# A change to a kernel

A Trainium2 kernel in raw Bass. Each change is traced through the code before it is run; then its result is given, and at the end why.

## The inputs

From the reference program:

~~~python
kernel_name = 'mk_gnn_preln_d2_gnn_r32_069f83'
~~~

The reference program's inputs, by name, type and shape:

~~~text
x: float32 [3125, 256]
src: int32 [50000]
dst: int32 [50000]
edge_type_16: int32 [50000]
edge_weight1: float32 [50000, 1]
L0_gnn_W_pool: float32 [256, 256]
L0_gnn_b_pool: float32 [256]
L0_gnn_W_self: float32 [256, 256]
L0_gnn_b_self: float32 [256]
L0_gnn_W_neigh: float32 [256, 256]
L0_gnn_b_neigh: float32 [256]
L1_gnn_task_embedding: float32 [256]
L1_gnn_edge_emb: float32 [16, 256]
L1_gnn_msg_W: float32 [256, 256]
L1_gnn_msg_b: float32 [256]
L1_gnn_att_W1: float32 [1024, 256]
L1_gnn_att_b1: float32 [256]
L1_gnn_att_W2: float32 [256, 1]
L1_gnn_att_b2: float32 [1]
L1_gnn_edge_scale: float32 []
L1_gnn_ma_W1: float32 [256, 512]
L1_gnn_ma_b1: float32 [512]
L1_gnn_ma_W2: float32 [512, 512]
L1_gnn_ma_b2: float32 [512]
L1_gnn_up_W1: float32 [512, 256]
L1_gnn_up_b1: float32 [256]
L1_gnn_up_W2: float32 [256, 256]
L1_gnn_up_b2: float32 [256]
L1_gnn_ua_W1: float32 [256, 512]
L1_gnn_ua_b1: float32 [512]
L1_gnn_ua_W2: float32 [512, 512]
L1_gnn_ua_b2: float32 [512]
L1_gnn_ln_g: float32 [256]
L1_gnn_ln_b: float32 [256]
~~~

## The kernel

This version passes the check below. Parts that the changes do not touch are left out, as marked.

~~~python
import concourse.bass as bass
from concourse import mybir
from contextlib import ExitStack
from itertools import count
def gnn_two_layers(nc, A, out):
    fp32, bf16, i32 = mybir.dt.float32, mybir.dt.bfloat16, mybir.dt.int32
    ALU, ACT, AX = mybir.AluOpType, mybir.ActivationFunctionType, mybir.AxisListType
    P = 128
    N, D = A["x"].shape
    E = A["src"].shape[0]
    TY = A["L1_gnn_edge_emb"].shape[0]
    WIN = P - TY
    NT = -(-N // WIN)
    LAST = N - (NT - 1) * WIN
    GN = 4
    NG = NT // GN
    assert NG * GN == NT and D == 2 * P
# ... lines 18 to 52 left out
    def bc(ap2, m):
        p, n = ap2.shape
        return ap2.rearrange("p (a n) -> p a n", a=1).to_broadcast([p, m, n])
# ... lines 56 to 58 left out
    def prow(ap1, p):
        return ap1.rearrange("(a n) -> a n", a=1).to_broadcast([p, ap1.shape[0]])
    top = ExitStack()
    with top:
# ... lines 63 to 85 left out
        x3 = x[:, :].rearrange("p (t d) -> p t d", t=NT)
        edgef4 = edgef[:, :].rearrange("p (g f k) -> p g f k", g=NGR, f=4)
        def bank(b, n=1):
            return ps[:, b * 512:(b + n) * 512]
# ... lines 90 to 102 left out
        wsT = sbt("wsT", [P, 2 * D], fp32, chains)
        wraw = sbt("wraw", [P, 3 * 2 * D], fp32, chains)
        tri = sbt("tri", [WIN, WIN], fp32, chains)
        ones = sbt("ones", [P, P], fp32, chains)
        first_sems = []
        b1 = ExitStack()
        with b1:
            def s(name, shape, dt):
                return sbt(name, shape, dt, b1)
            def s2(name, shape, dt, n=2):
                return [sbt(f"{name}{r}", shape, dt, b1) for r in range(n)]
            def sem(name):
                first_sems.append(nc.alloc_semaphore(name))
# ... lines 116 to 121 stand in the diff
            st = s("st", [WIN, NT * 6], fp32)
            mv = s("mv", [WIN, NT * 2], fp32)
            ve = s("ve", [WIN, NT], fp32)
            sd = s("sd", [WIN, NT], fp32)
            rs = s("rs", [WIN, NT], fp32)
            nb = s("nb", [WIN, NT], fp32)
            st3 = st[:, :].rearrange("p (t c) -> p t c", t=NT)
            mv3 = mv[:, :].rearrange("p (t c) -> p t c", t=NT)
            hT = s2("hT", [P, GN * 2 * WIN], fp32)
            hpb = s2("hpb", [WIN, GN * D], fp32)
            hpo = s2("hpo", [WIN, GN * D], fp32)
            x_pad = sem("x_pad")
            pads_set = sem("pads_set")
# ... lines 135 to 140 stand in the diff
            io_read = sem("io_read")
            wT_ps = sem("wT_ps")
            wT_ready = sem("wT_ready")
            bn = sem("bn")
            var_ready = sem("var_ready")
            sd_ready = sem("sd_ready")
            rs_ready = sem("rs_ready")
            nb_ready = sem("nb_ready")
            h_ready = sem("h_ready")
            t_ready = sem("t_ready")
            hT_ready = sem("hT_ready")
            mm_ready = sem("mm_ready")
# ... lines 153 to 158 left out
            def load_x(eng, i):
                if i < NG - 1:
                    eng.dma_start(x3[:, i * GN:(i + 1) * GN, :],
                                  A["x"][i * GN * WIN:(i + 1) * GN * WIN, :].rearrange("(t p) d -> p t d", p=WIN)).then_inc(x_in[i], 16)
                else:
                    eng.dma_start(x3[:, i * GN:NT - 1, :],
                                  A["x"][i * GN * WIN:(NT - 1) * WIN, :].rearrange("(t p) d -> p t d", p=WIN)).then_inc(x_in[i], 16)
                    whole = LAST // 16 * 16
                    eng.wait_ge(x_pad, 1)
                    eng.dma_start(x3[0:whole, NT - 1, :], A["x"][(NT - 1) * WIN:(NT - 1) * WIN + whole, :]).then_inc(x_in[i], 16)
                    eng.dma_start(x3[whole:LAST, NT - 1, :], A["x"][(NT - 1) * WIN + whole:N, :]).then_inc(x_in[i], 16)
            def x_parts(i):
                return 16 if i < NG - 1 else 48
            @block.sync
            def _(eng):
                for i in range(0, NG, 2):
                    load_x(eng, i)
                eng.wait_ge(pads_set, 1)
                most = (P - 1) * CH
                w1 = A["edge_weight1"].rearrange("e o -> (e o)")
                for t, a in ((chain_src, A["src"]), (chain_w, w1), (chain_dst, A["dst"])):
                    rows_of = a[0:most].rearrange("(p e) -> p e", e=CH)
                    eng.dma_start(t[0:WIN, :], rows_of[0:WIN, :]).then_inc(chain_in, 16)
                    eng.dma_start(t[WIN:P - 1, :], rows_of[WIN:P - 1, :]).then_inc(chain_in, 16)
                    eng.dma_start(t[P - 1:P, 0:CL], a[most:E].rearrange("(p e) -> p e", p=1)).then_inc(chain_in, 16)
                rows_of = A["dst"][0:most].rearrange("(p e) -> p e", e=CH)
                with nc.allow_non_contiguous_dma(reason="one element of each run"):
# ... lines 186 to 191 stand in the diff
                                  hpo[i % 2][:, :].rearrange("p (k d) -> p k d", k=GN)).then_inc(hpo_out[i % 2], 16)
                eng.wait_ge(chain_in, 16 * 12)
                for r in range(2):
                    eng.wait_ge(hpo_out[r], 16 * len(range(r, NG, 2)))
            @block.scalar
            def _(eng):
                eng.dma_start(wraw[:, 0:2 * D].rearrange("p (o i) -> p o i", o=2),
                              A["L0_gnn_W_pool"].rearrange("(o p) i -> p o i", p=P)).then_inc(wp_in, 16)
                for i in range(1, NG, 2):
                    load_x(eng, i)
                eng.dma_start(bpool[:, :], prow(A["L0_gnn_b_pool"], WIN)).then_inc(bias_in, 16)
                eng.wait_ge(wT_ps, 1)
# ... lines 204 to 208 left out
                for i in range(NG + 2):
                    if i + 1 < NG:
                        root(i + 1)
                    if i < NG:
# ... lines 213 to 216 left out
                        ins.then_inc(h_ready, 1)
                    if 1 <= i <= NG:
# ... lines 219 to 222 left out
                        eng.activation(hT[(i - 1) % 2][:, :].rearrange("p (k c) -> p k c", k=GN), src, ACT.Copy).then_inc(hT_ready, 1)
                    if i >= 2:
                        o = i - 2
                        eng.wait_ge(evac, o + 1)
                        if o >= 2:
                            eng.wait_ge(hpo_out[o % 2], 16 * (o // 2))
                        eng.activation(hpo[o % 2][:, :], hpb[o % 2][:, :], ACT.Relu).then_inc(hpo_ready, 1)
            @block.gpsimd
            def _(eng):
                eng.memset(ident[:, :], 0.0).then_inc(id_set, 1)
                eng.wait_ge(id_set, 1)
                eng.affine_select(out=ident[:, :], in_=ident[:, :], compare_op=ALU.not_equal, fill=1.0,
# ... lines 235 to 240 stand in the diff
                eng.wait_ge(wp_in, 16)
                for kin in range(2):
                    for o in range(2):
                        ins = eng.transpose(bank(7)[:, kin * D + o * P:kin * D + o * P + P],
                                            wraw[:, o * D + kin * P:o * D + kin * P + P], ident[:, :])
                ins.then_inc(wT_ps, 1)
                for i in range(NG + 1):
                    if i < NG:
                        eng.wait_ge(h_ready, i + 1)
                        to = bank(2 * (i % 2), 2)
                        for k in range(GN):
                            for hf in range(2):
                                at = (i * GN + k) * D + hf * P
                                ins = eng.transpose(to[:, k * 256 + hf * WIN:k * 256 + (hf + 1) * WIN],
                                                    up[0:WIN, at:at + P], ident[0:WIN, 0:WIN])
                        ins.then_inc(t_ready, 1)
                    if i >= 1:
# ... lines 258 to 263 left out
                        for k in range(GN):
                            for hf in range(2):
                                ins = eng.matmul(bank(4 + 2 * (o % 2), 2)[0:WIN, k * D:(k + 1) * D],
                                                 hT[o % 2][:, (k * 2 + hf) * WIN:(k * 2 + hf + 1) * WIN],
# ... lines 268 to 270 left out
            def _(eng):
# ... lines 272 to 277 left out
                eng.memset(ones[:, :], 1.0)
# ... lines 279 to 305 left out
                for i in range(NG + 2):
                    if i + 1 < NG:
                        stats(i + 1)
                    if i < NG:
                        scales(i)
                    if i >= 2:
# ... lines 312 to 317 left out
                        eng.tensor_tensor(hpb[o % 2][:, :].rearrange("p (k d) -> p k d", k=GN),
                                          bank(4 + 2 * (o % 2), 2)[0:WIN, :].rearrange("p (k d) -> p k d", k=GN),
                                          bc(bpool[:, :], GN), ALU.add).then_inc(evac, 1)
# ... lines 321 to 325 left out
        def over_groups(eng, step, ring, lag, ahead=0, back=4):
# ... lines 327 to 342 left out
        with b2:
            def s(name, shape, dt):
                return sbt(name, shape, dt, b2)
# ... lines 346 to 348 left out
            def sem2(name):
                second_sems.append(nc.alloc_semaphore(name))
                return second_sems[-1]
# ... lines 352 to 368 left out
            win_hot = s2("win_hot", [P, BJ * NT], bf16)
            cnt_n = s("cnt_n", [WIN, NT], fp32)
            end_f = s("end_f", [WIN, NT], fp32)
            end_z = s("end_z", [WIN, NT], fp32)
            end_t = s("end_t", [WIN, NT], fp32)
            end_0 = s("end_0", [WIN, NT], fp32)
            end_i = s("end_i", [WIN, NT], i32)
            keep = s("keep", [WIN, NT], fp32)
            tied_b = s("tied_b", [P, WIN], fp32)
            tied_w = s("tied_w", [P, NT], fp32)
            tied = up[:, 2560:2560 + NT * WIN]
            link = s("link", [P, P], fp32)
# ... lines 381 to 387 stand in the diff
            nat_f = acc[0:ER, 5 * ROW:7 * ROW]
            same = acc[0:ER, 7 * ROW:8 * ROW]
            blk = acc[0:ER, 8 * ROW:13 * ROW]
            junk = acc[:, 13 * ROW:14 * ROW]
            blk4 = blk.rearrange("p (b f e) -> p b f e", f=FLD, e=BLK)
            padb = s("padb", [1, FLD * BLK], fp32)
            cnt = s("cnt", [ER, NT + 1], fp32)
            j_i = s("j_i", [NGR, SG], i32)
            r_i = s("r_i", [NGR, SG * RB], i32)
            jf = s("jf", [NGR, SG], fp32)
            rf = s("rf", [NGR, SG * RB], fp32)
            s_f = s("s_f", [NGR, NT + 1], fp32)
# ... lines 400 to 443 left out
            tied_ready = sem2("tied_ready")
            link_set = sem2("link_set")
            link_out = sem2("link_out")
            link_in = sem2("link_in")
            turned = sem2("turned")
            ran = sem2("ran")
            unturned = sem2("unturned")
            carried = sem2("carried")
            ngot = [sem2(f"ngot{r}") for r in range(2)]
            chosen = sem2("chosen")
            merged = sem2("merged")
            n_turned = sem2("n_turned")
# ... lines 456 to 463 stand in the diff
            hT_ready = sem2("hT_ready2")
            mm_ready = sem2("mm_ready2")
            x_added = sem2("x_added")
            pads_set = sem2("pads_set2")
            edges_in = sem2("edges_in")
            blk_ready = sem2("blk_ready")
            blk_out = sem2("blk_out")
            cnt_ready = sem2("cnt_ready")
            starts_ready = sem2("starts_ready")
            want_ready = sem2("want_ready")
            want_out = sem2("want_out")
            want_in = sem2("want_in")
# ... lines 476 to 480 left out
            flds_ready = sem2("flds_ready")
            cols_ready = sem2("cols_ready")
            cols_taken = sem2("cols_taken")
            task_in = sem2("task_in")
            params_in = sem2("params_in")
            vec_ready = sem2("vec_ready")
            vec_taken = sem2("vec_taken")
            gain_ready = sem2("gain_ready")
            rows_in = sem2("rows_in")
            late_in = sem2("late_in")
            attw_in = sem2("attw_in")
            tps = sem2("tps")
# ... lines 493 to 502 stand in the diff
                return gath[j // GJ % RINGG][:, j % GJ * D:(j % GJ + 1) * D]
            def in_batch(q):
                return min(BJ, CH - q * BJ)
            def cols_in(eng, t, name, sem):
                with nc.allow_non_contiguous_dma(reason="vectors of a few hundred elements as columns"):
                    eng.dma_start(t, A[name].rearrange("(k p) -> p k", p=P)).then_inc(sem, 16)
            def rows_of(eng, t, name, sem):
                eng.dma_start(t.rearrange("p (k n) -> p k n", n=A[name].shape[1]),
                              A[name].rearrange("(k p) n -> p k n", p=P)).then_inc(sem, 16)
            @block.sync
            def _(eng):
# ... lines 514 to 521 stand in the diff
                    to = nat_ii[:, f * ROW:(f + 1) * ROW]
                    eng.dma_start(to[0:main, :], A[name][skip:skip + main * ROW].rearrange("(p e) -> p e", e=ROW)).then_inc(edges_in, 16)
                    for r in range(main, ER):
                        n = min(ROW, E - skip - r * ROW)
                        eng.dma_start(to[r:r + 1, 0:n], A[name][skip + r * ROW:skip + r * ROW + n].rearrange("(p e) -> p e", p=1)).then_inc(edges_in, 16)
                w1 = A["edge_weight1"].rearrange("e o -> (e o)")
                eng.dma_start(nat_w[0:main, :], w1[0:main * ROW].rearrange("(p e) -> p e", e=ROW)).then_inc(edges_in, 16)
                for r in range(main, ER):
                    n = min(ROW, E - r * ROW)
                    eng.dma_start(nat_w[r:r + 1, 0:n], w1[r * ROW:r * ROW + n].rearrange("(p e) -> p e", p=1)).then_inc(edges_in, 16)
                eng.wait_ge(link_set, 1)
                eng.dma_start(link_d.rearrange("(p o) -> p o", o=1), edge[:, 6:7]).then_inc(link_out, 16)
# ... lines 534 to 536 left out
                    cols_in(eng, t, name, task_in)
                for q in range(NHJ):
                    j0, j1 = q * HJ, min(CH, (q + 1) * HJ)
                    eng.wait_ge(stepped, j1)
                    eng.dma_start(hist_d[0:P * CH, :].rearrange("(p j) f -> p (j f)", p=P)[:, j0 * D:j1 * D],
                                  hist[q % RINGH][:, 0:(j1 - j0) * D]).then_inc(saved[q % RINGH], 16)
                    if q == 2:
                        eng.wait_ge(link_out, 32)
                        eng.dma_start(link[:, :], prow(link_d, P)).then_inc(link_in, 16)
                        rows_of(eng, attw[:, :], "L1_gnn_att_W1", attw_in)
                        rows_of(eng, upw1[:, :], "L1_gnn_up_W1", attw_in)
                    if q == 3:
                        eng.wait_ge(blk_ready, 2)
                        eng.dma_start(blocks_d[0:NB, :].rearrange("(p b) f -> p (b f)", p=ER), blk).then_inc(blk_out, 16)
                        eng.dma_start(blocks_d[NB:NB + 1, :], padb[:, :]).then_inc(blk_out, 16)
                    if q == 8:
                        eng.wait_ge(want_ready, 1)
                        eng.dma_start(want_d[0:SLOTS * RB].rearrange("(p c) -> p c", p=NGR), want_i[:, :]).then_inc(want_out, 16)
                        eng.dma_start(want_d[SLOTS * RB:RC * P].rearrange("(p c) -> p c", p=1), want_pad[:, :]).then_inc(want_out, 16)
                        eng.dma_start(win_d.rearrange("(p c) -> p c", p=NGR), w_i[:, :]).then_inc(want_out, 16)
                    if q == 9:
                        eng.wait_ge(want_out, 48)
# ... lines 559 to 565 stand in the diff
                        eng.dma_start(ab1, prow(A["L1_gnn_att_b1"], TY)).then_inc(rows_in, 16)
                        eng.dma_start(upb1, prow(A["L1_gnn_up_b1"], WIN)).then_inc(rows_in, 16)
                    if q == 12:
                        rows_of(eng, upw2[:, :], "L1_gnn_up_W2", late_in)
# ... lines 570 to 580 stand in the diff
                        first = (SG * RB - 1) * FLD * BLK + 1 * BLK + BLK - 1
                        with nc.allow_non_contiguous_dma(reason="one element of each group"):
# ... lines 583 to 593 stand in the diff
                            rows_of(eng, t, name, task_in)
                eng.wait_ge(late_in, 64)
            @block.gpsimd
            def _(eng):
                numbers = sorted(old.num for old in first_sems)
                assert numbers == list(range(numbers[0], numbers[-1] + 1))
                eng.sem_clear(range(numbers[0], numbers[-1] + 1))
                for q in range(NGJ):
                    if q >= RINGG:
                        eng.wait_ge(stepped, (q - RINGG + 1) * GJ)
                    for j in range(q * GJ, min(CH, (q + 1) * GJ)):
                        eng.indirect_dma_start(row_at(j), None, hp_d[:, :],
                                               bass.IndirectOffsetOnAxis(ap=chain_src[:, j:j + 1], axis=0)).then_inc(got[q % RINGG], 16)
                    if q == 0:
                        eng.iota(j_i[:, :], [[1, SG]], base=0, channel_multiplier=SG).then_inc(io_set2, 1)
                        eng.iota(r_i[:, :], [[0, SG], [1, RB]], base=0, channel_multiplier=0).then_inc(io_set2, 1)
                    if q == 29:
                        eng.wait_ge(want_in, 32)
                        eng.wait_ge(blk_out, 32)
                        for c in range(RC):
                            eng.indirect_dma_start(recs[:, c * FLD * BLK:(c + 1) * FLD * BLK], None, blocks_d[:, :],
                                                   bass.IndirectOffsetOnAxis(ap=want[:, c:c + 1], axis=0)).then_inc(recs_in, 16)
                for r in range(RINGH):
                    eng.wait_ge(saved[r], 16 * len(range(r, NHJ, RINGH)))
                eng.wait_ge(link_out, 32)
                eng.wait_ge(ends_out, 1)
                for i in range(NG):
                    if i >= 2:
                        eng.wait_ge(n_turned, i - 1)
                    for k in range(GN):
                        t = i * GN + k
                        eng.indirect_dma_start(ngb[i % 2][:, k * D:(k + 1) * D], None, hist_d[:, :],
                                               bass.IndirectOffsetOnAxis(ap=end_i[:, t:t + 1], axis=0)).then_inc(ngot[i % 2], 16)
            @block.scalar
            def _(eng):
# ... lines 629 to 640 left out
                for j in range(CH):
# ... lines 642 to 645 left out
                    if j == 3:
                        for n, w in enumerate((wsT, wn)):
                            eng.wait_ge(wT_ps, n + 1)
                            eng.activation(w[:, :], bank(n), ACT.Copy).then_inc(wT_ready, 1)
                    if j >= X0 and (j - X0) % XS == 0 and (j - X0) // XS < NG:
                        i = (j - X0) // XS
# ... lines 652 to 655 left out
                        eng.activation(hT[i % 2][:, :].rearrange("p (k c) -> p k c", k=GN), src, ACT.Copy).then_inc(hT_ready, 1)
                    if j == J_VEC:
                        first_layer(0, mab1)
                    if j == J_VEC + 2:
                        first_layer(1, uab1)
                    if j == J_VEC + 6:
                        second_layer(0, mab2)
                    if j == J_VEC + 8:
# ... lines 664 to 666 left out
                for i in range(NG):
# ... lines 668 to 671 left out
            def _(eng):
# ... lines 673 to 675 left out
                        for o in range(2):
                            ins = eng.transpose(bank(n)[:, kin * D + o * P:kin * D + o * P + P],
                                                wraw[:, ((n + 1) * 2 + o) * D + kin * P:((n + 1) * 2 + o) * D + kin * P + P], ident[:, :])
                    ins.then_inc(wT_ps, 1)
                for i in range(NG):
                    if i >= 1:
                        eng.wait_ge(hT_ready, i)
                    for k in range(GN):
                        for hf in range(2):
                            at = (i * GN + k) * D + hf * P
                            ins = eng.transpose(bank(4, 2)[:, k * 256 + hf * WIN:k * 256 + (hf + 1) * WIN],
                                                up[0:WIN, at:at + P], ident[0:WIN, 0:WIN])
# ... lines 688 to 703 stand in the diff
                def product(b, w, v, k_of):
                    for f in range(4):
                        for k in range(k_of):
                            ins = eng.matmul(bank(b)[:, f:f + 1], w[:, k * 2 * D + f * P:k * 2 * D + f * P + P],
                                             v[:, k:k + 1], start=k == 0, stop=k == k_of - 1)
                    ins.then_inc(vec_ready, 1)
                def task_products():
                    eng.wait_ge(task_in, 16 * 10)
                    product(4, maw1, task, 2)
                    product(5, uaw1, task, 2)
                    eng.wait_ge(vec_taken, 1)
                    product(6, maw2, v1[:, 0:4], 4)
# ... lines 716 to 754 left out
                def turn_fields():
                    eng.wait_ge(flds_ready, 1)
                    for f, b in enumerate((0, 1, 3, 4, 5)):
# ... lines 758 to 761 left out
                for q in range(NBJ):
                    j = B0 + q * BS
                    if j - BS < J_FLD + 4 <= j:
                        turn_fields()
                    if j - BS < J_FLD + 40 <= j:
                        eng.wait_ge(cols_taken, FLD)
                        turn_weights()
                    if j - BS < J_VEC <= j:
                        task_products()
                    if j - BS < J_VEC + 20 <= j:
                        type_rows()
                    if j - BS < J_VEC + 24 <= j:
                        message_weights()
                    if j - BS < J_VEC + 36 <= j:
# ... lines 776 to 783 left out
                eng.matmul(bank(1)[0:WIN, 0:NT], ones[0:WIN, 0:WIN], cnt_n[:, :], start=True, stop=True)
# ... lines 785 to 814 left out
                for i in range(NG):
                    if i + 1 < NG:
# ... lines 817 to 819 left out
            def _(eng):
# ... lines 821 to 852 left out
                                             scalar=smask[:, j:j + 1], in1=row_at(j), op0=ALU.add, op1=ALU.max).then_inc(stepped, 1)
                def set_pads():
                    n3 = nat_ii[:, :].rearrange("p (f e) -> p f e", f=4)
                    eng.memset(n3[:, 0:3:2, :], 0)
                    eng.memset(n3[:, 1:4:2, :], int(NPAD))
                    eng.memset(nat_w, 0.0).then_inc(pads_set, 1)
                    eng.memset(cnt[:, :], 0.0)
                    eng.memset(zero[:, :], 0.0)
                    eng.memset(end_0[:, :], 0.0)
                    eng.memset(padb[:, 0:BLK], 0.0)
                    eng.memset(padb[:, BLK:2 * BLK], NPAD)
                    eng.memset(padb[:, 2 * BLK:4 * BLK], 0.0)
# ... lines 865 to 873 stand in the diff
                        after(eng.tensor_copy(part_i[:, :], quo[:, :]))
                    if part == 1:
                        after(eng.tensor_copy(quo[:, :], part_i[:, :]))
                        after(eng.scalar_tensor_tensor(out=low[:, :], in0=quo[:, :], scalar=float(-WIN), in1=own[:, :],
                                                       op0=ALU.mult, op1=ALU.add))
                    if part == 2:
                        after(eng.tensor_scalar(off[:, :], low[:, :], 0.0, None, ALU.is_lt))
                        after(eng.tensor_tensor(quo[:, :], quo[:, :], off[:, :], ALU.subtract))
                    if part == 3:
                        after(eng.tensor_scalar(off[:, :], low[:, :], float(WIN), None, ALU.is_ge))
                        after(eng.tensor_tensor(quo[:, :], quo[:, :], off[:, :], ALU.add))
                    if part == 4:
# ... lines 886 to 909 left out
                def slots(part):
                    if part == 0:
                        eng.wait_ge(io_set2, 2)
                        eng.tensor_copy(jf[:, :], j_i[:, :])
                        after(eng.tensor_copy(rf[:, :], r_i[:, :]))
                        eng.wait_ge(starts_ready, 1)
                        after(eng.tensor_copy(s_f[:, :], bank(3)[0:NGR, 0:NT + 1]))
                        after(eng.tensor_copy(s_i[:, :], s_f[:, :]))
                        after(eng.tensor_scalar(fb_i[:, :], s_i[:, :], BLK.bit_length() - 1, None, ALU.arith_shift_right))
                        after(eng.tensor_copy(fb[:, :], fb_i[:, :]))
                    if part == 1:
                        after(eng.scalar_tensor_tensor(out=nsl[:, :], in0=fb[:, 0:NT], scalar=float(-BLK), in1=s_f[:, 1:NT + 1],
                                                       op0=ALU.mult, op1=ALU.add))
                        after(eng.tensor_scalar(nsl_i[:, :], nsl[:, :], float(P - 1), None, ALU.add))
                        after(eng.tensor_scalar(nsl_i[:, :], nsl_i[:, :], P.bit_length() - 1, None, ALU.arith_shift_right))
                        after(eng.tensor_copy(nsl[:, :], nsl_i[:, :]))
                        after(eng.tensor_tensor_scan(cum[:, :], nsl[:, :], zero[:, :], 0.0, ALU.add, ALU.add))
                    if part == 2:
                        for k in range(SG):
                            eng.tensor_scalar(junk[0:NGR, k * NT:(k + 1) * NT], cum[:, :], jf[:, k:k + 1], 0.0, ALU.is_le, ALU.add,
                                              accum_out=wf[:, k:k + 1])
                            ins = eng.scalar_tensor_tensor(out=junk[0:NGR, 128 + k * NT:128 + (k + 1) * NT], in0=cum[:, :],
                                                           scalar=jf[:, k:k + 1], in1=nsl[:, :], op0=ALU.is_le, op1=ALU.mult,
                                                           accum_out=cp[:, k:k + 1])
                        after(ins)
                    if part == 3:
                        for k in range(SG):
                            ins = eng.scalar_tensor_tensor(out=junk[0:NGR, 256 + k * (NT + 1):256 + (k + 1) * (NT + 1)], in0=iof[0:NGR, 0:NT + 1],
                                                           scalar=wf[:, k:k + 1], in1=fb[:, :], op0=ALU.is_equal, op1=ALU.mult,
                                                           accum_out=sb0[:, k:k + 1])
                        eng.tensor_scalar(w0[:, :], wf[:, :], float(WIN), None, ALU.mult)
                        eng.tensor_copy(w_i[:, :], wf[:, :])
                        after(eng.tensor_tensor(cp[:, :], jf[:, :], cp[:, :], ALU.subtract))
                        after(eng.scalar_tensor_tensor(out=sb0[:, :], in0=cp[:, :], scalar=float(RB), in1=sb0[:, :],
                                                       op0=ALU.mult, op1=ALU.add))
                        after(eng.tensor_tensor(wantf[:, :].rearrange("p (k r) -> p k r", k=SG), bi(sb0[:, :], RB),
                                                rf[:, :].rearrange("p (k r) -> p k r", k=SG), ALU.add))
                        eng.tensor_scalar(want_i[:, :], wantf[:, :], float(NB), None, ALU.min).then_inc(want_ready, 1)
# ... lines 948 to 968 left out
                def take_field(f):
# ... lines 970 to 973 left out
                    else:
                        at = {3: 0, 4: 1, 2: 2, 1: 3}[f]
                        eng.tensor_copy(edgef4[:, :, at, :], src).then_inc(cols_taken, 1)
                def batch(q):
# ... lines 978 to 981 left out
                    eng.tensor_tensor(node_hot[r][:, 0:n * WIN].rearrange("p (k c) -> p k c", k=n), bc(iob[:, 0:WIN], n),
                                      bi(node_b[:, jj], WIN), ALU.is_equal)
                    eng.tensor_tensor(win_hot[r][:, 0:n * NT].rearrange("p (k c) -> p k c", k=n), bc(iob[:, 0:NT], n),
# ... lines 985 to 1035 left out
                        eng.tensor_scalar(keep[:, :], bank(3)[0:WIN, 0:NT], -1.0, NEG, ALU.add, ALU.mult)
                        after(eng.tensor_copy(end_t[:, :], bank(1)[0:WIN, 0:NT]))
                        after(eng.tensor_tensor_scan(end_f[:, :], end_t[:, :], end_0[:, :], 0.0, ALU.add, ALU.add))
                        after(eng.tensor_tensor(end_f[:, :], end_f[:, :], end_t[:, :], ALU.subtract))
                        after(eng.tensor_tensor(end_f[:, :], bank(0)[0:WIN, 0:NT], end_f[:, :], ALU.add))
                    if part == 2:
                        eng.tensor_scalar(end_z[:, :], cnt_n[:, :], 0.0, None, ALU.is_equal)
                        after(eng.tensor_scalar(end_t[:, :], end_f[:, :], -1.0, float(P * CH + 1), ALU.mult, ALU.add))
                        after(eng.tensor_tensor(end_t[:, :], end_t[:, :], end_z[:, :], ALU.mult))
                        after(eng.scalar_tensor_tensor(out=end_f[:, :], in0=end_f[:, :], scalar=-1.0, in1=end_t[:, :],
                                                       op0=ALU.add, op1=ALU.add))
                        eng.tensor_copy(end_i[:, :], end_f[:, :]).then_inc(ends_out, 1)
# ... lines 1048 to 1055 stand in the diff
                        tie()
                    if j == J_NAT:
# ... lines 1058 to 1065 stand in the diff
                    if j - J_CNT - NT - 3 in range(4):
                        slots(j - J_CNT - NT - 3)
                    if j - J_FLD in range(4):
                        slot_fields(j - J_FLD)
                    if j - J_FLD - 20 in range(FLD):
                        take_field(j - J_FLD - 20)
                    if j == J_VEC:
                        weights(0)
                    if j == J_VEC + 16:
                        weights(1)
                    if j - J_VEC - 28 in range(3):
                        weights(j - J_VEC - 26)
                    if j == J_VEC + 50:
                        weights(5)
                    if j >= B0 and (j - B0) % BS == 0 and (j - B0) // BS < NBJ:
                        batch((j - B0) // BS)
                    if j - B0 - NBJ * BS - 4 in (0, 8, 9):
                        ends((0, 8, 9).index(j - B0 - NBJ * BS - 4))
                    if j - B0 - NBJ * BS in range(NT):
                        t = j - B0 - NBJ * BS
# ... lines 1086 to 1093 left out
                for i in range(NG):
# ... lines 1095 to 1108 left out
        def has_tiles(i):
            return not isinstance(i, int) or 0 <= i < NG
        def over_tiles(eng, step, lag=1, ahead=0):
            step(0)
            with eng.Fori(0, NG - 1 - ahead) as i:
                step(i + 1)
            for i in range(NG - ahead, NG + lag):
                step(i)
        b3 = ExitStack()
        with b3:
            def s(name, shape, dt):
                return sbt(name, shape, dt, b3)
            def sem(name):
                return b3.enter_context(nc.semaphore(name))
# ... lines 1123 to 1130 left out
            hT = s("hT_b", [P, GN * 2 * WIN], fp32)
# ... lines 1132 to 1146 left out
            h_ready = sem("h_ready_b")
# ... lines 1148 to 1165 left out
            def _(eng):
                def step(i):
                    if has_tiles(i):
                        to = ph_d[bass.ds(i * (GN * WIN), GN * WIN), :].rearrange("(k p) d -> p k d", p=WIN)
                        eng.wait_ge(h_ready, i + 1)
# ... lines 1171 to 1175 left out
                eng.dma_start(qw3[WIN:P, :, :], bc(rpart, NT + 1)).then_inc(types_in, 16)
                over_tiles(eng, step, 0)
                eng.wait_ge(types_in, 16)
                eng.wait_ge(h_stored, 16 * NG)
                eng.wait_ge(p_stored, 16 * NG)
            @block.tensor
            def _(eng):
                def step(i):
                    if has_tiles(i - 1):
                        eng.wait_ge(h_ready, i)
# ... lines 1186 to 1199 left out
                    if has_tiles(i - 1):
                        wait(eng, u_out, i - 1)
                        wait(eng, q_res, i - 1)
                        for b, w in ((4, attw[:, 2 * D:4 * D]), (2, attw[:, 0:2 * D]), (6, upw1[:, 0:2 * D])):
                            for k in range(GN):
                                for hf in range(2):
                                    ins = eng.matmul(bank(b, 2)[0:WIN, k * D:(k + 1) * D],
                                                     hT[:, (k * 2 + hf) * WIN:(k * 2 + hf + 1) * WIN],
# ... lines 1208 to 1211 left out
            def _(eng):
                def step(i):
                    if has_tiles(i):
# ... lines 1215 to 1222 left out
                        ins.then_inc(h_ready, 1)
# ... lines 1224 to 1258 left out
            def _(eng):
                def step(i):
                    if has_tiles(i - 1):
                        eng.wait_ge(t_ready, i)
                        eng.sem_inc(hop_v, 1)
                        eng.tensor_copy(hT[:, :].rearrange("p (k c) -> p k c", k=GN),
# ... lines 1265 to 1297 left out
        with b4:
# ... lines 1299 to 1330 left out
            def _(eng):
                def step(g, r, n):
                    wait(eng, hot_ready, g - 1)
                    key_r = key[r % 2]
                    eng.dma_start(key_r[0:WIN, :], prow(node_row_d[bass.ds(g * GW, GW)], WIN)).then_inc(key_in[r % 2], 16)
                    eng.dma_start(key_r[WIN:P, :], prow(type_row_d[bass.ds(g * GW, GW)], TY)).then_inc(key_in[r % 2], 16)
# ... lines 1337 to 1350 left out
            def _(eng):
# ... lines 1352 to 1354 left out
                def step(g, r, n):
# ... lines 1356 to 1363 left out
                    if has(g - 1):
# ... lines 1365 to 1371 left out
                        for k in range(SG):
                            at = place[q][:, k * P:k * P + WIN]
                            ins = eng.activation(at, at, ACT.Copy, scale=logit[q][:, k:k + 1])
# ... lines 1375 to 1377 left out
            def _(eng):
                def step(g, r, n):
# ... lines 1380 to 1393 left out
                    if has(g - 2):
# ... lines 1395 to 1397 left out
                        for k in range(SG):
                            at = bank(4 + 2 * (r % 2), 2)[:, k * 256:(k + 1) * 256]
                            to = place[q % 3][:, k * P:k * P + WIN]
                            for hf in range(2):
                                eng.matmul(at[:, hf * WIN:(hf + 1) * WIN],
                                           gath[q][:, k * 2 * D + D + hf * P:k * 2 * D + D + hf * P + P], to, start=True, stop=True)
                            ins = eng.matmul(at[:, 2 * WIN:2 * WIN + TY], place[q % 3][:, k * P:(k + 1) * P],
# ... lines 1405 to 1408 left out
            def _(eng):
# ... lines 1410 to 1418 left out
                def step(g, r, n):
                    if has(g - 3):
                        w = windows(eng, g - 3)
                    if has(g):
# ... lines 1423 to 1427 left out
                        eng.tensor_tensor(types[r % 3][:, :].rearrange("p (k t) -> p k t", k=SG), bc(iof[:, 0:TY], SG),
                                          bi(edgef[:, bass.ds(e0, SG)], TY), ALU.is_equal)
                        eng.tensor_tensor(place[r % 3][:, :].rearrange("p (k t) -> p k t", k=SG)[:, :, 0:WIN], bc(iof[:, 0:WIN], SG),
# ... lines 1431 to 1451 left out
        with b5:
            def s(name, shape, dt):
                return sbt(name, shape, dt, b5)
            def sem(name):
                return b5.enter_context(nc.semaphore(name))
# ... lines 1457 to 1502 left out
            def _(eng):
                for t, name in ((upb2, "L1_gnn_up_b2"), (lng, "L1_gnn_ln_g"), (lnb, "L1_gnn_ln_b")):
                    eng.dma_start(t[:, :], prow(A[name], WIN)).then_inc(consts_in, 16)
# ... lines 1506 to 1512 left out
                def store(i):
                    eng.wait_ge(out_ready, i + 1)
                    eng.sem_inc(hop_s, 1)
                    eng.dma_start(out[bass.ds(i * (GN * WIN), GN * WIN), :].rearrange("(k p) d -> p k d", p=WIN),
                                  x3[:, bass.ds(i * GN, GN), :]).then_inc(stored, 16)
                with eng.Fori(0, NG - 1) as i:
                    store(i)
                eng.wait_ge(out_ready, NG)
                full = (NT - 1) * WIN
                eng.dma_start(out[(NG - 1) * GN * WIN:full, :].rearrange("(k p) d -> p k d", p=WIN),
                              x3[:, (NG - 1) * GN:NT - 1, :]).then_inc(stored, 16)
                eng.dma_start(out[full:N, :], x3[0:LAST, NT - 1, :]).then_inc(stored, 16)
                eng.wait_ge(stored, 16 * (NG + 1))
            @block.gpsimd
            def _(eng):
                eng.wait_ge(consts_in, 48)
                def add_c2(i):
                    ug = up[0:WIN, bass.ds(i * (GN * D), GN * D)].rearrange("p (k d) -> p k d", k=GN)
                    eng.tensor_tensor(ug, ug, bc(c2[:, :], GN), ALU.add).then_inc(uc_ready, 1)
                def step(i):
# ... lines 1533 to 1536 left out
                    eng.tensor_tensor(hg, hg, bc(upb2[:, :], GN), ALU.add).then_inc(hb_ready, 1)
                    xg = x3[:, bass.ds(i * GN, GN), :]
                    eng.tensor_tensor(xg, xg, bc(lnb[:, :], GN), ALU.add).then_inc(xb_ready, 1)
# ... lines 1540 to 1542 left out
            def _(eng):
                def step(i):
# ... lines 1545 to 1557 left out
                    if has_tiles(i):
                        wait(eng, u_ready, i)
                        eng.wait_ge(tt_out, i + 1)
                        for k in range(GN):
                            at = bank(2, 2)[0:WIN, k * D:(k + 1) * D]
                            for hf in range(2):
                                eng.matmul(at, sums[:, k * ACW1 + hf * WIN:k * ACW1 + (hf + 1) * WIN], mc[:, hf * D:(hf + 1) * D],
                                           start=hf == 0, stop=False)
                            ins = eng.matmul(at, tt[:, k * WIN:(k + 1) * WIN], em[:, :], start=False, stop=True)
# ... lines 1567 to 1611 left out
            def _(eng):
# ... lines 1613 to 1650 left out
                eng.wait_ge(bn, NG * 3)
# ... lines 1652 to 1657 left out
                def put(i):
# ... lines 1659 to 1662 left out
                    eng.tensor_tensor(yg3, yg3, bc(lng[:, :], GN), ALU.mult).then_inc(gained, 1)
# ... lines 1664 to 1669 left out
def kernel(**inputs):
# ... lines 1671 to 1681 left out
    for i, (shape, dtype) in enumerate(_OUTS):
# ... lines 1683 to 1687 left out
~~~

## The check

Each version is built for the chip and then run in the instruction-level simulator with its race detector on. The run must end, and the outputs must be finite and agree with the reference within bounds. A version can fail by a data race, a semaphore race, a deadlock, NaN or inf, wrong values, a read of memory that it has not written, or a refusal by the build. The simulator fills memory that was never written with NaN and refuses most reads of bytes that still belong to an earlier tile. The race detector takes semaphore waits and drains, with what follows from them, as order. Queue order serves between TensorE's matmuls and transposes, except in the row-tile case below; on another engine it does not order a compute instruction's write after an earlier compute instruction's read, whatever the distance. It also counts as data races, when nothing orders them, two engines on one PSUM bank and 32-partition quadrant, reads included; two matmuls from different row tiles of one tiling mode into one bank and quadrant; and two Pool instructions in which different Q7 cores both read or both write the same 16 partitions, the cores being counted from each operand's start partition. A wait on an engine's compute instruction covers its earlier compute instructions. Most reads of SBUF or PSUM bytes last written under another tensor's name are refused, padding included.

## Change 1, to the kernel above

~~~diff
--- before.py
+++ after.py
@@ -116,6 +116,8 @@
                 return first_sems[-1]
             wpT = s("wpT", [P, 2 * D], fp32)
             bpool = s("bpool", [WIN, D], fp32)
+            bself = s("bself", [WIN, D], fp32)
+            bneigh = s("bneigh", [WIN, D], fp32)
             io_i = s("io_i", [P, P], i32)
             pc_i = s("pc_i", [P, 1], i32)
             wrap = s("wrap", [P, 1], fp32)
@@ -135,6 +137,8 @@
             x_in = [sem(f"x_in{i}") for i in range(NG)]
             wp_in = sem("wp_in")
             bias_in = sem("bias_in")
+            sum_in = sem("sum_in")
+            bsum_ready = sem("bsum_ready")
             chain_in = sem("chain_in")
             io_set = sem("io_set")
             id_set = sem("id_set")
@@ -186,6 +190,8 @@
                     eng.dma_start(chain_next[0:P - 2, :], rows_of[1:P - 1, 0:1]).then_inc(chain_in, 16)
                     eng.dma_start(chain_next[P - 2:P - 1, :], A["dst"][most:most + 1].rearrange("(p e) -> p e", e=1)).then_inc(chain_in, 16)
                     eng.dma_start(chain_prev[1:P, :], rows_of[:, CH - 1:CH]).then_inc(chain_in, 16)
+                eng.dma_start(bself[:, :], prow(A["L0_gnn_b_self"], WIN)).then_inc(sum_in, 16)
+                eng.dma_start(bneigh[:, :], prow(A["L0_gnn_b_neigh"], WIN)).then_inc(sum_in, 16)
                 for i in range(NG):
                     eng.wait_ge(hpo_ready, i + 1)
                     eng.dma_start(hp_d[i * GN * WIN:(i + 1) * GN * WIN, :].rearrange("(k p) d -> p k d", p=WIN),
@@ -235,6 +241,13 @@
                                   base=0, pattern=[[-1, P]], channel_multiplier=1).then_inc(id_set, 1)
                 eng.iota(io_i[:, :], [[1, P]], base=0, channel_multiplier=0).then_inc(io_set, 1)
                 eng.iota(pc_i[:, :], [[0, 1]], base=0, channel_multiplier=1).then_inc(io_set, 1)
+                eng.wait_ge(sum_in, 32)
+                eng.tensor_tensor(bself[:, :], bself[:, :], bneigh[:, :], ALU.add).then_inc(bsum_ready, 1)
+                eng.wait_ge(bsum_ready, 1)
+                for i in range(NG):
+                    eng.wait_ge(h_ready, i + 1)
+                    g3 = x3[:, i * GN:(i + 1) * GN, :]
+                    eng.tensor_tensor(g3, g3, bc(bself[:, :], GN), ALU.add)
             @block.tensor
             def _(eng):
                 eng.wait_ge(id_set, 2)
@@ -381,7 +394,6 @@
             run = s("run", [P, 2 * (P + 1)], fp32)
             carry = s("carry", [P, D], fp32)
             ngb = [gath[r][0:WIN, :] for r in range(2)]
-            brow = s("brow", [1, 3 * D], fp32)
             hT = s2("hT_s", [P, GN * 2 * WIN], fp32)
             nat_ii = acc[0:ER, 0:4 * ROW].bitcast(i32)
             nat_w = acc[0:ER, 4 * ROW:5 * ROW]
@@ -456,8 +468,6 @@
             n_put = sem2("n_put")
             io_set2 = sem2("io_set2")
             w_in = sem2("w_in")
-            b_in = sem2("b_in")
-            bsum_ready = sem2("bsum_ready")
             wT_ps = sem2("wT_ps2")
             wT_ready = sem2("wT_ready2")
             t_ready = sem2("t_ready2")
@@ -493,10 +503,10 @@
             tv = sem2("tv")
             T_TASK, T_EMB, T_VW, T_MC = range(1, 5)
             block = b2.enter_context(nc.Block())
-            X0, XS = 6, 5
+            X0, XS = 6, 11
             B0, BS = 48, 6
-            J_NAT, J_CNT, J_FLD = 9, 15, 130
-            J_VEC = 240
+            J_NAT, J_CNT, J_FLD = 9, 15, 190
+            J_VEC = 268
             def state_at(j):
                 return hist[j // HJ % RINGH][:, j % HJ * D:(j % HJ + 1) * D]
             def row_at(j):
@@ -514,8 +524,6 @@
                 for n, name in ((1, "L0_gnn_W_self"), (2, "L0_gnn_W_neigh")):
                     eng.dma_start(wraw[:, n * 2 * D:(n + 1) * 2 * D].rearrange("p (o i) -> p o i", o=2),
                                   A[name].rearrange("(o p) i -> p o i", p=P)).then_inc(w_in, 16)
-                for n, name in enumerate(("L0_gnn_b_self", "L0_gnn_b_neigh")):
-                    eng.dma_start(brow[:, n * D:(n + 1) * D], prow(A[name], 1)).then_inc(b_in, 16)
                 eng.wait_ge(pads_set, 1)
                 main = ER // 16 * 16
                 for f, name, skip in ((1, "dst", 0), (3, "dst", 1), (0, "src", 0), (2, "edge_type_16", 0)):
@@ -559,7 +567,7 @@
                         with nc.allow_non_contiguous_dma(reason="a small table of indices turned over"):
                             eng.dma_start(want[:, :], want_d.rearrange("(c p) -> p c", p=P)).then_inc(want_in, 16)
                         eng.dma_start(wins[:, :], win_d.rearrange("(a c) -> a c", a=1)).then_inc(want_in, 16)
-                    if q == 10:
+                    if q == 13:
                         eng.wait_ge(x_added, NG)
                         eng.dma_start(emb, A["L1_gnn_edge_emb"]).then_inc(params_in, 16)
                         rows_of(eng, msgw, "L1_gnn_msg_W", params_in)
@@ -570,11 +578,11 @@
                         eng.dma_start(w2b[:, :], prow(A["L1_gnn_att_W2"].rearrange("d o -> (d o)"), P)).then_inc(late_in, 16)
                         eng.dma_start(b2c[:, :], prow(A["L1_gnn_att_b2"], P)).then_inc(late_in, 16)
                         eng.dma_start(esc[:, :], prow(A["L1_gnn_edge_scale"], P)).then_inc(late_in, 16)
-                    if q == 14:
+                    if q == 16:
                         eng.wait_ge(recs_in, 16 * RC)
                         eng.dma_start(rec_d.rearrange("(c p) f -> p c f", p=P),
                                       recs.rearrange("p (c f) -> p c f", c=RC)).then_inc(recs_out, 16)
-                    if q == 15:
+                    if q == 17:
                         eng.wait_ge(recs_out, 16)
                         eng.dma_start(nat, rec_d[0:SLOTS * RB, :].rearrange("(g b) f -> g (b f)", g=NGR)).then_inc(nat_in, 16)
                         flat = rec_d.rearrange("r f -> (r f)")
@@ -583,11 +591,11 @@
                             eng.dma_start(prev[1:NGR, :],
                                           flat[0:(NGR - 1) * per].rearrange("(g c) -> g c", c=per)[:, first:first + 1])\
                                .then_inc(nat_in, 16)
-                    if q == 20:
+                    if q == 25:
                         eng.wait_ge(rows_ready, 2)
                         for d, t in ((node_row_d, row_n), (type_row_d, row_t)):
                             eng.dma_start(d.rearrange("(g e) -> g e", g=NGR), t).then_inc(rows_out, 16)
-                    if q == 24:
+                    if q == 28:
                         eng.wait_ge(cols_taken, FLD)
                         eng.wait_ge(rows_out, 32)
                         for t, name in ((maw1, "L1_gnn_ma_W1"), (uaw1, "L1_gnn_ua_W1"), (maw2, "L1_gnn_ma_W2"), (uaw2, "L1_gnn_ua_W2")):
@@ -688,16 +696,14 @@
                     ins.then_inc(t_ready, 1)
                     if i == 0:
                         eng.wait_ge(wT_ready, 1)
-                        eng.wait_ge(bsum_ready, 1)
                     else:
                         eng.wait_ge(x_added, i)
                     eng.wait_ge(hT_ready, i + 1)
                     for k in range(GN):
-                        at = bank(6, 2)[0:WIN, k * D:(k + 1) * D]
                         for hf in range(2):
-                            eng.matmul(at, hT[i % 2][:, (k * 2 + hf) * WIN:(k * 2 + hf + 1) * WIN],
-                                       wsT[:, hf * D:(hf + 1) * D], start=hf == 0, stop=False)
-                        ins = eng.matmul(at, ones[0:1, 0:WIN], brow[:, 2 * D:3 * D], start=False, stop=True)
+                            ins = eng.matmul(bank(6, 2)[0:WIN, k * D:(k + 1) * D],
+                                             hT[i % 2][:, (k * 2 + hf) * WIN:(k * 2 + hf + 1) * WIN],
+                                             wsT[:, hf * D:(hf + 1) * D], start=hf == 0, stop=hf == 1)
                     ins.then_inc(mm_ready, 1)
                 eng.wait_ge(cnt_ready, NT)
                 eng.matmul(bank(3)[0:NGR, 0:NT + 1], ones[0:ER, 0:NGR], cnt[:, :], start=True, stop=True).then_inc(starts_ready, 1)
@@ -865,9 +871,6 @@
                     eng.memset(padb[:, 4 * BLK:5 * BLK], -NPAD).then_inc(blk_ready, 1)
                     eng.memset(want_pad[:, :], NB)
                     eng.memset(prev[:, :], -1.0)
-                def sum_biases():
-                    eng.wait_ge(b_in, 32)
-                    eng.tensor_tensor(brow[:, 2 * D:3 * D], brow[:, 0:D], brow[:, D:2 * D], ALU.add).then_inc(bsum_ready, 1)
                 def split_nodes(part):
                     if part == 0:
                         after(eng.tensor_scalar(quo[:, :], own[:, :], 1.0 / WIN, 0.5 / WIN - 0.5, ALU.mult, ALU.add))
@@ -1048,8 +1051,6 @@
                 set_pads()
                 for j in range(CH):
                     chain(j)
-                    if j == 1:
-                        sum_biases()
                     if 2 <= j < 7:
                         split_nodes(j - 2)
                     if j == 7:
@@ -1058,8 +1059,8 @@
                         fields()
                     if J_CNT <= j < J_CNT + NT:
                         count_window(j - J_CNT + 1)
-                    if j >= X0 + 3 and (j - X0 - 3) % XS == 0 and (j - X0 - 3) // XS < NG:
-                        i = (j - X0 - 3) // XS
+                    if j >= X0 + 10 and (j - X0 - 10) % XS == 0 and (j - X0 - 10) // XS < NG:
+                        i = (j - X0 - 10) // XS
                         eng.wait_ge(mm_ready, i + 1)
                         xg = x[:, i * GN * D:(i + 1) * GN * D]
                         eng.tensor_tensor(xg, bank(6, 2)[0:WIN, :], xg, ALU.add).then_inc(x_added, 1)
~~~

### Trace

1. Hunks in order.
 - Block 1 gains SBUF `bself`, `bneigh` [WIN, D] fp32 and semaphores `sum_in`, `bsum_ready`.
 - Block 1 sync gains two DMAs, +16 each on `sum_in`.
 - Block 1 gpsimd sums the two biases and adds the sum to `x3` group by group after `h_ready`.
 - Block 2 loses `brow`, `b_in`, its `bsum_ready`, two DMAs and `sum_biases`.
 - Constants: `XS` 5 to 11, `J_FLD` 130 to 190, `J_VEC` 240 to 268. `X0`, `J_NAT`, `J_CNT`, `B0` stay.
 - Sync stages move: q 10 to 13, 14 to 16, 15 to 17, 20 to 25, 24 to 28. Stages 8 and 9 stay.
 - Tensor drops the `bsum_ready` wait and the ones-row matmul into banks 6 and 7; `stop` moves to `hf == 1`.
 - Vector adds banks 6 and 7 to x at `j = X0 + 10 + i * XS`, where it was `X0 + 3 + i * XS`.

2. Bias load. Both DMAs write whole [WIN, D] tiles, and the reader has `eng.wait_ge(sum_in, 32)`. Two DMAs share the semaphore, but 32 is the full total, which the Trainium skill's DMA page gives as the point at which all data has landed. No smaller value is waited for. This order holds.

3. Bias sum on gpsimd. `bself` is read and written at the same addresses in one instruction, all operands are SBUF fp32, and `eng.wait_ge(bsum_ready, 1)` stands before the first read of the sum. Every operand starts at partition 0, so each Q7 core keeps its own 16 partitions. The neighbours before it are the iotas into `io_i` and `pc_i`, other bytes. Legal and ordered.

4. Does the in-place add on `x3` race with readers of x in block 1? `h_ready` comes from the scalar engine's last instruction of group i (`ins.then_inc(h_ready, 1)`), which covers its earlier ones. Transposes read `up`, not x. The lines of `stats`, `scales` and the activation are left out; the semaphore names bn, var, sd, rs, nb, h suggest that group i's statistics precede `h_ready`. Nothing printed contradicts the order. Group i touches only its own GN tiles, so later loads and statistics are on other bytes.

5. The adds carry no increment, and block 2's vector reads x. The blocks are separated at `nc.Block()`, and block 2 starts with `eng.sem_clear` of all first semaphores, which relies on the same separation. The new semaphores go through `sem`, so they enter `first_sems` and the contiguous range. What the end of a block emits is not printed; no fault can be shown here.

6. Value. Before: x + (h Ws + b). After: (x + b) + h Ws. The bias still reaches each of the WIN rows once, and h was taken from x before the add. The difference is rounding only.

7. Tensor group in banks 6 and 7. For each k, `start=hf == 0` and `stop=hf == 1`. k = 0, 1 lie in bank 6 and k = 2, 3 in bank 7. Starting k = 1 clears the bank's bits, but k = 0 is complete by then and its data stays. The accumulation is right. Space in block 2 falls by 3072 B; block 1 grows by 2048 B, and its total cannot be formed.

8. Removed waits: `wait_ge(b_in, 32)` and tensor's `wait_ge(bsum_ready, 1)`. Both guarded only `brow`, which has gone. The tensor loop still waits for `wT_ready`, `x_added` and `hT_ready`.

9. Schedule of the x adds. Vector posts `x_added` i + 1 at j = 16 + 11i: 16, 27, 38, 49, 60 and so on. Scalar posts `hT_ready` i + 1 at j = 6 + 11i. Before the change the adds were at 9 + 5i: 9, 14, 19, 24, 29. Which later vector waits need the tensor queue to be past its x loop?

10. The tensor queue after that loop reads `eng.wait_ge(cnt_ready, NT)` and then the matmul into bank 3 with `.then_inc(starts_ready, 1)`. Both stand at the indentation of the `for i in range(NG)`, so they are issued only after iteration NG - 1. That iteration holds `eng.wait_ge(x_added, i)` with i = NG - 1. Hence `starts_ready` needs `x_added` to reach NG - 1.

11. Vector produces `x_added` = NG - 1 at index i = NG - 2, at j = 16 + 11(NG - 2) = 11NG - 6. Before the change it was 9 + 5(NG - 2) = 5NG - 1.

12. Vector consumes `starts_ready` in `slots(0)`: `eng.wait_ge(starts_ready, 1)`, called when `j - J_CNT - NT - 3 in range(4)`, first at j = 15 + 4NG + 3 = 18 + 4NG. `J_CNT` did not move. The producer must not come after the consumer on the same in-order queue: 11NG - 6 <= 18 + 4NG, which holds only for NG <= 3. The old constants needed 5NG - 1 <= 18 + 4NG, true up to NG = 19.

13. What is NG? Its value is not printed as a number, though it follows from `NT = -(-N // WIN)` and `NG = NT // GN`; here it is only bounded, from sizes. `tied = up[:, 2560:2560 + NT * WIN]` lies in `up`, which holds NT * D = 256 NT columns of h. If `up` is that wide, 256 NT >= 2560 + NT * WIN. With TY = 16 (the input is `edge_type_16`) and WIN = 112 this gives NT >= 18, so NG >= 5. The `junk` pieces at 0 and 128, each holding SG pieces of NT columns, with SG = 4 from the 256-column slots of two banks, point to NT <= 32. So NG is from 5 to 8.

14. By hand for NG = 8, NT = 32. `slots(0)` is at j = 50. By then vector has posted `x_added` 1 to 4, at j = 16, 27, 38, 49. Tensor iteration 4 may pass `wait_ge(x_added, 4)`, but its `wait_ge(hT_ready, 5)` needs scalar at j = 50, and iteration 5 needs `x_added` 5, due at vector j = 60. Vector stands at j = 50 on `starts_ready`, tensor waits for `x_added` 5. For NG = 5: `slots(0)` at j = 38, `x_added` 4 due at j = 49. It blocks too.

15. Can another instruction give `starts_ready`? The printed matmul after the loop is its producer, and the wait in `slots` is unconditional. The cycle holds on any timing, because both queues are in order.

16. Remaining places. Sync at q = 13 waits `x_added` NG, at vector j = 16 + 77 = 93 for NG = 8; the save DMA of that stage is issued before the wait, but the stage is never usefully reached. Stages 16, 17, 25 and 28 depend on HJ, which is not printed. Stage q = 8 waits `want_ready`, which comes from `slots(3)`, so sync stalls behind the same cycle.

17. Weighing. The bias move is ordered and numerically equivalent as far as printed. The stretched `XS` with `J_CNT` unchanged puts the x adds after the vector wait that needs them. That cycle is certain for NG >= 4, and the sizes point to at least 5. The expected first failure is a hang in block 2 between vector, at `starts_ready`, and tensor, at `x_added`.

Verdict before the run: it deadlocks (chance of passing: 6 in 100).

### Result

The version deadlocked.

~~~text
DeadlockException: Deadlock detected!
simulate(): machine quiescent with 9 timeline(s) still parked — deadlock:
  Core 0: DVE waits for PE, PE waits for DVE.
  The program has branches, so an instruction said to be still to come may never run.
  Core 0: DVE is stuck at I-3728 (TensorCopy, kernel.py:919): starts_ready (Sem175) is 0 and must be >= 1. PE I-2789 (Matmult, kernel.py:709) would add 1, but comes 43 instructions after I-2741, where PE is stuck.
  Core 0: PE is stuck at I-2741 (EventSemaphore, just before kernel.py:704): x_added (Sem169) is 3 and must be >= 4. DVE I-3768 (TensorTensor, kernel.py:1066) would add 1, but comes 26 instructions after I-3728, where DVE is stuck; 3 more instructions would add to it.
  Core 0: SP is stuck at I-566 (DMACopy, kernel.py:549): stepped (Sem140) is 47 and must be >= 48. DVE I-3738 (TensorScalarPtr, kernel.py:858) would add 1, but comes 5 instructions after I-3728, where DVE is stuck; 343 more instructions would add to it.
  Core 0: ACT is stuck at I-2189 (EventSemaphore, just before kernel.py:664): t_ready2 (Sem166) is 5 and must be >= 6. PE I-2758 (Matmult, kernel.py:694) would add 1, but comes 16 instructions after I-2741, where PE is stuck; 1 more instruction would add to it.
  Core 0: PL is stuck at I-906 (RegisterMove, just before kernel.py:613): stepped (Sem140) is 47 and must be >= 48. DVE I-3738 
~~~

## Trying a fix

Steps 10 to 14 found it. Messages give NG = 3 + 1 + 3 = 7: vector stands at j = 46 on `starts_ready`, `x_added` 3, fourth add due at 49. Six adds are needed by 46, so 16 + 5 * XS <= 46 gives `XS` = 6.

~~~diff
--- before.py
+++ after.py
@@ -504,5 +504,5 @@
             T_TASK, T_EMB, T_VW, T_MC = range(1, 5)
             block = b2.enter_context(nc.Block())
-            X0, XS = 6, 11
+            X0, XS = 6, 6
             B0, BS = 48, 6
             J_NAT, J_CNT, J_FLD = 9, 15, 190
~~~

Adds fall at j = 16, 22, 28, 34, 40, 46 and 52. The sixth precedes `slots(0)` within j = 46, so tensor can leave its loop, also before the third batch at 60. Scalar at 6 + 6i needs the add at 4 + 6i, a margin of two steps, which rests on left-out lines. Space and counts do not change. Moved stages or the bias sum in block 1 may hide a second fault, but a pass is more likely. Chance of passing: 72 in 100.

The patched version passed the check.

The run confirms that `XS` = 6 removes the cycle, in the simulator; the patched version was not run on a chip. It cures the fault by placing the sixth add before `slots(0)`, both in j = 46, and adds no wait. It gives up most of the stretch of `XS` from 5 to 11, and keeps the bias move. The bound has no slack: 6NG + 4 <= 18 + 4NG ends at NG = 7, so an assert beside `X0, XS = 6, 6` is worth adding. The reading of scalar's margin and of the batch at 60 rested on left-out lines, as partly said; no run tested either alone.

## Why change 1 failed

The deciding rule comes from the code: two in-order queues may not each wait for something that the other issues only later. The skill pages make VectorE strict FIFO and keep matmuls in program order, so a chip would hang too (not run). Before the change, with `XS` 5 and the add at `X0 + 3`, the sixth add came at j = 34, twelve steps before `slots(0)`. That order in vector's queue kept the cycle away; the change moved the add to `X0 + 10` and stretched the stride, and the order was lost.

The trace in hindsight. Steps 10 to 12 decided it, and they hold. Step 16 derived sync's stall from stage q = 8 and `want_ready`; the message has SP stopped on `stepped` >= 48, held by the same cycle but not by `want_ready`.

Step 13 inferred NG "from 5 to 8" from the widths of `up` and `junk`, partly a guess; the message gives 7. Step 14's case NG = 8 was therefore illustrative; at 7 tensor stops one trip earlier, at `x_added` 4. Steps 4 and 5 rested on left-out lines. The patched version keeps the bias move and passes with no race reported, which supports them in the simulator only. The moved sync stages passed as they stood, and the trace named no second fault.

To carry over. When the stride or offset of a loop in a hand-interleaved schedule changes, find every wait on the same queue whose producer sits behind a loop on another queue that waits for this one's increments. The last increment which that other loop needs must be issued before the wait; here it is the sixth, and the seventh may come later. Include stages whose constants did not move.
